# A change to a kernel

A Trainium2 kernel in raw Bass. Each change is traced through the code before it is run; then its result is given, and at the end why.

## The inputs

From the reference program:

~~~python
kernel_name = 'mk_seq_postln_d1_jaxref_r8_812c93'
~~~

The reference program's inputs, by name, type and shape:

~~~text
L0_attn_hidden_states: float32 [4, 256, 256]
L0_attn_W_in: float32 [10304, 256]
L0_attn_conv_w: float32 [6144, 4]
L0_attn_conv_b: float32 [6144]
L0_attn_dt_bias: float32 [64]
L0_attn_A_log: float32 [64]
L0_attn_D: float32 [64]
L0_attn_norm_weight: float32 [4096]
L0_attn_W_out: float32 [256, 4096]
L0_ffn_sim_matrix: float32 [256, 32]
L0_ffn_gates: float32 [32]
L0_ffn_w_q: float32 [32, 64, 256]
L0_ffn_w_k: float32 [32, 64, 256]
L0_ffn_w_v: float32 [32, 64, 256]
L0_ffn_o_weights: float32 [32, 64, 256]
~~~

## The kernel

This version passes the check below. Parts that the changes do not touch are left out, as marked.

~~~python
from contextlib import ExitStack
import concourse.bass as bass
from concourse import mybir
F32 = mybir.dt.float32
F32R = mybir.dt.float32r
BF16 = mybir.dt.bfloat16
ALU = mybir.AluOpType
ACT = mybir.ActivationFunctionType
AX_X = mybir.AxisListType.X
P = 128
BATCH, SEQ, DM = 4, 256, 256
TOK = BATCH * SEQ
NTT = TOK // P
KT = DM // P
HEADS, HD, NSTATE, GROUPS = 64, 64, 128, 8
HG = HEADS // GROUPS
PAIRS = HG // 2
GCH = HG * HD
XT = GCH // P
CONV_T = XT + 2
NT = CONV_T + XT
TAPS = 4
BLK = 3 * P
NPART = 3
HALF = TOK // 2
EPS = 1e-5
EXPERTS, EH = 32, 64
QUART = 4
EHQ = EH // QUART
TOPK = EXPERTS // 2
NEG = -3.4028234663852886e38
CONV_U = 2 * CONV_T
GATE_U = 2 * XT
UNITS = CONV_U + GATE_U
QS = BATCH * PAIRS
BESIDE = [
# ... lines 37 to 40 left out
]
Y_BUF = [0, 1, 2, 0]
SPLIT_T = 5
BIG = 1e30
MISC = ([("x0", 0), ("x1", 0), ("s", 0)]
        + [use for step in BESIDE for use in step if use[0] not in ("u", "ob")] + [("q", 3), ("oa", 3)])
MISCS = len(MISC)
MISC_AT = {use: i for i, use in enumerate(MISC)}
DT_STEPS, CS_STEPS, LN2 = 3, 29, 47
LN1, V_SEQ, V_NORM, V_EXP, V_ROUTE = 19, 28, 29, 46, 50
CONSTS = 14
def kernel_body(nc, xT, x_rows, w_in, w_dt, conv_wb, dt_bias, a_log, d_norm,
                          w_out, sim, gates, w_v, w_o, out):
    with ExitStack() as ctx:
        def sb(name, shape, dt=F32):
            return ctx.enter_context(nc.sbuf_tensor(name, shape, dt))
        def sem(name):
            return ctx.enter_context(nc.semaphore(name))
        cs_l_dram = nc.dram_tensor("cs_l_dram", (BATCH, NPART, HEADS, BLK), BF16, kind="Internal").ap()
        cs_s_dram = nc.dram_tensor("cs_s_dram", (BATCH, NPART, HEADS, SEQ), BF16, kind="Internal").ap()
# ... lines 61 to 64 left out
        w_lo = sb("w_lo", [P, NT, KT, P], F32R)
        conv = [sb(f"conv{k}", [P, CONV_T * TOK]) for k in range(2)]
        gate = sb("gate", [P, XT * TOK])
        xdt = [sb(f"xdt{k}", [P, 2, GCH]) for k in range(2)]
        cs_l = [sb(f"cs_l{k}", [2 * NPART, HG, BLK], BF16) for k in range(2)]
        cs_s = [sb(f"cs_s{k}", [2 * NPART, HG, SEQ], BF16) for k in range(2)]
        mix = [sb(f"mix{k}", [P, 2, BLK]) for k in range(2)]
        score = [sb(f"score{k}", [P, BLK]) for k in range(2)]
        y = [sb(f"y{k}", [P, XT, SEQ]) for k in range(3)]
        squares = sb("squares", [P, XT, SEQ])
        sq_half = sb("sq_half", [P, 2, SEQ])
        sq_sum = sb("sq_sum", [P, SEQ])
        wo_raw = sb("wo_raw", [P, XT, DM])
        wo_nw = sb("wo_nw", [P, XT, DM])
        acc = sb("acc", [P, NTT, DM])
        res = sb("res", [P, NTT, DM])
        dt_tok = sb("dt_tok", [P, NTT, HEADS])
        ident = sb("ident", [P, P])
        ident_b = sb("ident_b", [P, P], BF16)
        above = sb("above", [P, P], BF16)
        ones = sb("ones", [P, P])
        taps_of = [sb(f"taps{k}", [P, CONV_T, TAPS + 1]) for k in range(2)]
        dnw = [sb(f"dnw{k}", [P, 2, XT]) for k in range(2)]
        dtb = sb("dtb", [HEADS, 1])
        alog = sb("alog", [HEADS, 1])
# ... lines 90 to 93 left out
        mhalf = sb("mhalf", [P, 64])
        bns = sb("bns", [P, NTT, 6])
        bna = sb("bna", [P, NTT, 2])
        lnr = sb("lnr", [P, NTT])
# ... lines 98 to 108 left out
        def head_rows(t, k, w=TOK):
            return t[0:HEADS, k * TOK:k * TOK + w]
# ... lines 111 to 121 left out
        NB = EHQ * QUART * BATCH
# ... lines 123 to 125 left out
        comb = conv[1][0:EH, 4096:4096 + TOK].rearrange("h (b t) -> h b t", b=BATCH)
        x2 = gate[:, 0:NTT * DM].rearrange("p (t d) -> p t d", t=NTT)
        def bank(name):
            return ctx.enter_context(nc.psum_tensor(name, [P, 512], F32))
        proj = [bank("proj0"), bank("proj1")]
        lmat = ctx.enter_context(nc.psum_tensor("lmat", [P, 2, 512], F32))
        yps = [bank("yps0"), bank("yps1")]
        misc = [bank("misc0"), bank("misc1")]
        x_loaded = sem("x_loaded")
        small_loaded = sem("small_loaded")
        w_loaded = sem("w_loaded")
        wo_loaded = sem("wo_loaded")
        taps_loaded = [sem("taps_loaded0"), sem("taps_loaded1")]
        dnw_loaded = [sem("dnw_loaded0"), sem("dnw_loaded1")]
        cs_stored = sem("cs_stored")
        cs_loaded = [sem("cs_loaded0"), sem("cs_loaded1")]
        res_loaded = sem("res_loaded")
        experts_loaded = sem("experts_loaded")
        out_stored = sem("out_stored")
        consts = sem("consts")
        x_hi_done = sem("x_hi_done")
        x_lo_done = sem("x_lo_done")
        w_hi_done = sem("w_hi_done")
        w_lo_done = sem("w_lo_done")
        dt_ps = sem("dt_ps")
        a_step = sem("a_step")
        v_step = sem("v_step")
        pool_step = sem("pool_step")
        proj_ready = sem("proj_ready")
        tap_done = sem("tap_done")
        conv_done = sem("conv_done")
        gate_done = sem("gate_done")
        silu_done = sem("silu_done")
        misc_ready = sem("misc_ready")
        misc_free = sem("misc_free")
        l_ready = sem("l_ready")
        exp_done = sem("exp_done")
        mix_done = sem("mix_done")
        y_ready = sem("y_ready")
        y_free = sem("y_free")
# ... lines 166 to 171 left out
        acc_done = sem("acc_done")
# ... lines 173 to 177 left out
        tap_step = sem("tap_step")
        normed = sem("normed")
        def misc_no(g, kind, b):
            return g * MISCS + MISC_AT[(kind, b)]
        def misc_bank(kind, b):
            return misc[MISC_AT[(kind, b)] % 2]
        def unit_bank(u):
            return lmat[:, u - 2 * SPLIT_T, :] if 2 * SPLIT_T <= u < CONV_U else proj[u % 2][:, :]
        def conv_tile(k, j):
            return conv[k][:, j * TOK:(j + 1) * TOK]
        block = ctx.enter_context(nc.Block())
        @block.sync
        def _(sp):
            sp.dma_start(x_raw, xT).then_inc(x_loaded, 16)
            sp.dma_start(wdt[:, :, :], w_dt).then_inc(small_loaded, 16)
            sp.dma_start(dtb[:, :], dt_bias).then_inc(small_loaded, 16)
            sp.dma_start(alog[:, :], a_log).then_inc(small_loaded, 16)
            sp.dma_start(w_raw[:, 0:NT * KT * P], w_in[0]).then_inc(w_loaded, 16)
            for k in range(2):
                sp.dma_start(taps_of[k][:, :, :], conv_wb[k]).then_inc(taps_loaded[k], 16)
            sp.dma_start(dnw[0][:, :, :], d_norm[0]).then_inc(dnw_loaded[0], 16)
            sp.dma_start(simw[:, :, :], sim).then_inc(small_loaded, 16)
            sp.dma_start(sig[:, :], gates).then_inc(small_loaded, 16)
            sp.dma_start(wo_raw[:, :, :], w_out[0]).then_inc(wo_loaded, 16)
            sp.dma_start(res[:, :, :], x_rows).then_inc(res_loaded, 16)
            sp.wait_ge(w_lo_done, 2)
            sp.dma_start(w_raw[:, 0:NT * KT * P], w_in[1]).then_inc(w_loaded, 16)
            sp.wait_ge(v_step, CS_STEPS)
            for b in range(BATCH):
                sp.dma_start(cs_l_dram[b].rearrange("k h l -> h k l"), part_l[:, b]).then_inc(cs_stored, 16)
                sp.dma_start(cs_s_dram[b].rearrange("k h l -> h k l"), neg_s[:, b]).then_inc(cs_stored, 16)
            sp.wait_ge(cs_stored, 2 * 16 * BATCH)
            sp.wait_ge(consts, CONSTS)
            def load_cs(g, b):
                h = slice(HG * g, HG * g + HG) if isinstance(g, int) else bass.ds(HG * g, HG)
                sp.dma_start(cs_l[b % 2][0:NPART, :, :], cs_l_dram[b, :, h, :]).then_inc(cs_loaded[b % 2], 16)
                sp.dma_start(cs_s[b % 2][NPART:2 * NPART, :, :], cs_s_dram[b, :, h, :]) \
                    .then_inc(cs_loaded[b % 2], 16)
            load_cs(0, 0)
            load_cs(0, 1)
            def step(g, k, weights, next_group):
                def turn_cs(b):
                    if b < 2 or next_group:
                        sp.wait_ge(l_ready, QS * g + PAIRS * (b + 1))
                        if b < 2:
                            load_cs(g, b + 2)
                        else:
                            load_cs(g + 1, b - 2)
                turn_cs(0)
                if weights:
                    sp.wait_ge(conv_done, CONV_U * (g + 1))
                    sp.dma_start(taps_of[k][:, :, :], conv_wb[g + 2]).then_inc(taps_loaded[k], 16)
                    sp.wait_ge(w_lo_done, 2 * g + 4)
                    sp.dma_start(w_raw[:, 0:NT * KT * P], w_in[g + 2]).then_inc(w_loaded, 16)
                if next_group:
                    sp.wait_ge(gated, 1 + BATCH * g)
                    sp.dma_start(dnw[1 - k][:, :, :], d_norm[g + 1]).then_inc(dnw_loaded[1 - k], 16)
                    sp.wait_ge(wo_scaled, g + 1)
                    sp.dma_start(wo_raw[:, :, :], w_out[g + 1]).then_inc(wo_loaded, 16)
                for b in range(1, BATCH):
                    turn_cs(b)
# ... lines 239 to 250 left out
            for t in range(NTT):
                sp.wait_ge(normed, t + 1)
                sp.dma_start(out_rows[:, t, :], x2[:, t, :]).then_inc(out_stored, 16)
            sp.wait_ge(out_stored, 16 * NTT)
        @block.tensor
        def _(pe):
            def unit(n, u):
                j, half = (u // 2, u % 2) if u < CONV_U else \
                    (CONV_T + (u - CONV_U) % XT, (u - CONV_U) // XT)
                if u == 0:
                    pe.wait_ge(w_lo_done, 2 * n + 1)
                if u == 2 * SPLIT_T:
                    pe.wait_ge(w_lo_done, 2 * n + 2)
                if u in (0, 1):
                    if not (isinstance(n, int) and n == 0):
                        pe.wait_ge(gate_done, GATE_U * n - 1 + u)
                elif u < 2 * SPLIT_T:
                    pe.wait_ge(conv_done, CONV_U * n + u - 1)
                elif u < CONV_U:
                    if not (isinstance(n, int) and n == 0):
                        pe.wait_ge(mix_done, QS * n + 1)
                elif u < CONV_U + 2:
                    pe.wait_ge(conv_done, CONV_U * n + u - CONV_U + 2 * SPLIT_T - 1)
                else:
                    pe.wait_ge(gate_done, GATE_U * n + u - CONV_U - 1)
                parts = [(w, x, k) for k in range(KT) for w, x in ((w_hi, x_hi), (w_hi, x_lo), (w_lo, x_hi))]
                for i, (w, x, k) in enumerate(parts):
                    mm = pe.matmul(unit_bank(u), lhsT=w[:, j, k, :],
                                   rhs=x[:, k, half * HALF:(half + 1) * HALF],
                                   start=(i == 0), stop=(i == len(parts) - 1))
                mm.then_inc(proj_ready, 1)
            def misc_wait(g, kind, b):
                pe.wait_ge(misc_free, misc_no(g, kind, b) + 1)
            def turn(g, k, b, c):
                if b == 0 and c == 0:
                    pe.wait_ge(silu_done, 3 * g + 3)
                misc_wait(g, f"x{c}", b)
                for j in range(XT):
                    mm = pe.transpose(misc_bank(f"x{c}", b)[:, j * P:(j + 1) * P],
                                      conv_tile(k, j)[:, b * SEQ + c * P:b * SEQ + (c + 1) * P], ident[:, :])
                mm.then_inc(misc_ready, 1)
            def scores(g, k, b):
                misc_wait(g, "s", b)
                bt, ct = conv_tile(k, XT), conv_tile(k, XT + 1)
                t0 = b * SEQ
                pe.matmul(misc_bank("s", b)[:, 0:SEQ], lhsT=bt[:, t0:t0 + P], rhs=ct[:, t0:t0 + SEQ],
                          start=True, stop=True)
                pe.matmul(misc_bank("s", b)[:, SEQ:BLK], lhsT=bt[:, t0 + P:t0 + SEQ],
                          rhs=ct[:, t0 + P:t0 + SEQ], start=True, stop=True).then_inc(misc_ready, 1)
            def differences(g, q):
                b, p = q // PAIRS, q % PAIRS
                if p == 0:
                    pe.wait_ge(cs_loaded[b % 2], 32 * (2 * g + b // 2 + 1))
                pe.wait_ge(mix_done, QS * g + q + 1)
                for i in range(2):
                    h = 2 * p + i
# ... lines 307 to 315 left out
            def mixed(g, q):
                b, p = q // PAIRS, q % PAIRS
                pe.wait_ge(mix_done, QS * g + q + 2)
                pe.wait_ge(y_free, QS * g + q + 1)
                yp = yps[q % 2]
                for i in range(2):
# ... lines 322 to 331 left out
            def sum_squares(g, b):
                misc_wait(g, "q", b)
                pe.wait_ge(sqsum_done, BATCH * g + b + 1)
                for t in range(2):
                    mm = pe.matmul(misc_bank("q", b)[:, t:t + 1], lhsT=sq_sum[:, t * P:(t + 1) * P],
                                   rhs=ones[:, 0:1], start=True, stop=True)
                mm.then_inc(misc_ready, 1)
            def project_out(g, b, t):
                if t == 0:
                    misc_wait(g, "oa", b)
                    if b == 0:
                        pe.wait_ge(wo_scaled, g + 1)
                for j in range(XT):
                    mm = pe.matmul(misc_bank("oa", b)[:, t * DM:(t + 1) * DM],
                                   lhsT=y[Y_BUF[b]][:, j, t * P:(t + 1) * P], rhs=wo_nw[:, j, :],
                                   start=(j == 0), stop=(j == XT - 1))
                if t == 1:
                    mm.then_inc(misc_ready, 1)
            def open_group(g, k):
                turn(g, k, 0, 0)
                turn(g, k, 0, 1)
                scores(g, k, 0)
                differences(g, 0)
            def step(g, k, project):
                for q in range(QS):
                    if q >= 1:
                        differences(g, q)
                        mixed(g, q - 1)
                    for what, i in BESIDE[q]:
                        if what == "u":
                            if project:
                                unit(g + 1, i)
                        elif what in ("x0", "x1"):
                            turn(g, k, i, int(what[1]))
                        elif what == "s":
                            scores(g, k, i)
                        elif what == "q":
                            sum_squares(g, i)
                        else:
                            project_out(g, i, ("oa", "ob").index(what))
                def units(first, count):
                    if project:
                        for u in range(first, first + count):
                            unit(g + 1, u)
                project_out(g, BATCH - 2, 1)
                mixed(g, QS - 1)
                units(2 * SPLIT_T, 6)
                sum_squares(g, BATCH - 1)
                units(2 * SPLIT_T + 6, 1)
                project_out(g, BATCH - 1, 0)
                units(2 * SPLIT_T + 7, 1)
                project_out(g, BATCH - 1, 1)
                units(2 * SPLIT_T + 8, 2)
                if project:
                    open_group(g + 1, 1 - k)
# ... lines 387 to 408 left out
            for t in range(NTT):
                pe.wait_ge(tail_v, LN1 + t)
                if t % 2 == 0 and t >= 4:
                    pe.wait_ge(tail_a, t // 2 - 1)
# ... lines 413 to 423 left out
            mm.then_inc(tail_pe, 1)
            pe.wait_ge(tail_v, V_SEQ)
            for k in range(KT):
                pe.matmul(yps[1][0:BATCH, 0:EXPERTS], lhsT=seqT[:, k, :], rhs=simw[:, k, :],
# ... lines 428 to 434 left out
            mm.then_inc(tail_pe, 1)
            pe.wait_ge(tail_v, V_ROUTE)
            for w in range(2):
                mm = pe.matmul(yps[0][:, 16 + w * BATCH:16 + (w + 1) * BATCH],
                               lhsT=small[:, 12 + 4 * w:16 + 4 * w, :], rhs=ident[0:BATCH, 0:BATCH],
                               start=True, stop=True)
            mm.then_inc(tail_pe, 1)
            pe.wait_ge(tail_v, V_ROUTE + 2)
            pe.wait_ge(experts_loaded, 16 * 2 * QUART)
            for w, src, dst in ((0, wv_sb, misc[0]), (1, wo_sb, misc[1])):
# ... lines 445 to 450 left out
            for b in range(BATCH):
# ... lines 452 to 459 left out
                if b == 1:
                    pe.wait_ge(tail_v, V_ROUTE + 3)
                    for bb in range(BATCH):
                        for k in range(KT):
                            mm = pe.transpose(lmat[0:EH, bb // 2, (bb % 2) * DM + k * P:(bb % 2) * DM + (k + 1) * P],
                                              woT[:, k, :, bb], ident[:, :])
                    mm.then_inc(wo_turned, 1)
            pe.wait_ge(tail_v, V_ROUTE + 4)
            for t in range(NTT):
                pe.wait_ge(tail_a, BATCH + 2 + t // 2)
                if t >= 2:
                    pe.wait_ge(tail_v, V_ROUTE + 4 + t - 1)
                b = t // 2
                pe.matmul(yps[t % 2][:, 0:DM], lhsT=comb[:, b, (t % 2) * P:(t % 2 + 1) * P],
                          rhs=wo_b[:, b, :], start=True, stop=True).then_inc(tail_pe, 1)
        @block.scalar
        def _(act):
            def split_hi(n, part):
                lo, hi = (0, SPLIT_T) if part == 0 else (SPLIT_T, NT)
                act.wait_ge(w_loaded, 16 * n + 16)
                if not (isinstance(n, int) and n == 0):
                    act.wait_ge(proj_ready, UNITS * n - (UNITS - 2 * SPLIT_T if part == 0 else 0))
                act.activation(w_hi[:, lo:hi, :, :].rearrange("p t k c -> p (t k c)"),
                               w_raw[:, lo * KT * P:hi * KT * P], ACT.Copy).then_inc(w_hi_done, 1)
            def first_tap(n, k, u, loads):
                j, half = u // 2, u % 2
                if u == 0 and not (isinstance(n, int) and n < 1):
                    act.wait_ge(gated, 1 + BATCH * (n - 1))
                if u == 0:
                    act.wait_ge(taps_loaded[k], 16 * (loads + 1))
                act.wait_ge(proj_ready, UNITS * n + u + 1)
                act.activation(conv_tile(k, j)[:, half * HALF:(half + 1) * HALF], unit_bank(u), ACT.Identity,
                               bias=taps_of[k][:, j, TAPS:TAPS + 1],
                               scale=taps_of[k][:, j, TAPS - 1:TAPS]).then_inc(tap_done, 1)
            def silu(n, k, i):
                act.wait_ge(conv_done, CONV_U * n + 4 * (i + 1))
                v = conv[k][:, 2 * i * TOK:2 * (i + 1) * TOK]
                act.activation(v, v, ACT.Silu).then_inc(silu_done, 1)
            def gate_unit(n, u):
                half, j = u // XT, u % XT
                if j == 0:
                    if not (isinstance(n, int) and n == 0):
                        act.wait_ge(gated, 1 + BATCH * (n - 1) + 2 * half + 2)
                    elif half == 0:
                        act.wait_ge(cs_stored, 2 * 16 * BATCH)
                act.wait_ge(proj_ready, UNITS * n + CONV_U + u + 1)
                act.activation(gate[:, j * TOK + half * HALF:j * TOK + (half + 1) * HALF],
                               proj[u % 2][:, :], ACT.Silu).then_inc(gate_done, 1)
            def silus_and_gates(n, k, last):
                if last is not None:
                    square(*last)
                gate_unit(n, 0)
                gate_unit(n, 1)
                silu(n, k, 0)
                gate_unit(n, 2)
                gate_unit(n, 3)
                silu(n, k, 1)
                gate_unit(n, 4)
                gate_unit(n, 5)
                silu(n, k, 2)
                gate_unit(n, 6)
                gate_unit(n, 7)
            def square(g, b):
                act.wait_ge(gated, 1 + BATCH * g + b + 1)
                act.activation(squares[:, :, :], y[Y_BUF[b]][:, :, :], ACT.Square).then_inc(sq_done, 1)
            def step(turn, k, project, split):
                g = 2 * turn + k
                def first_taps(q):
                    for what, u in BESIDE[q]:
                        if what == "u" and project:
                            first_tap(g + 1, 1 - k, u, turn + k)
                for q in range(QS):
                    b, p = q // PAIRS, q % PAIRS
                    if q >= 1:
                        first_taps(q - 1)
                    act.wait_ge(l_ready, QS * g + q + 1)
                    act.activation(lmat[:, :, 0:BLK], lmat[:, :, 0:BLK], ACT.Exp, scale=-1.0).then_inc(exp_done, 1)
                    if p == 1 and b >= 1:
                        square(g, b - 1)
                    if q == 5 and project:
                        split_hi(g + 1, 1)
                    if q == 15 and split:
                        split_hi(g + 2, 0)
                first_taps(QS - 1)
                if project:
                    for u in range(2 * SPLIT_T, CONV_U):
                        first_tap(g + 1, 1 - k, u, turn + k)
                    silus_and_gates(g + 1, 1 - k, (g, BATCH - 1))
                else:
                    square(g, BATCH - 1)
            act.wait_ge(x_loaded, 16)
            act.activation(x_hi[:, :, :], x_raw, ACT.Copy).then_inc(x_hi_done, 1)
            split_hi(0, 0)
            split_hi(0, 1)
            act.wait_ge(dt_ps, 2)
            act.wait_ge(small_loaded, 16 * 5)
            for half in range(2):
                cols = slice(half * HALF, (half + 1) * HALF)
                act.activation(sp_abs[:, cols], proj[half][0:HEADS, :], ACT.Abs, bias=dtb[:, :]) \
                    .then_inc(a_step, 1)
            act.wait_ge(a_step, 2)
            act.activation(sp_abs, sp_abs, ACT.Exp, scale=-1.0).then_inc(a_step, 1)
            act.activation(neg_a[:, :], alog[:, :], ACT.Exp).then_inc(a_step, 1)
            act.wait_ge(a_step, 4)
            act.activation(sp_abs, sp_abs, ACT.Ln, bias=1.0).then_inc(a_step, 1)
            act.activation(simsq[:, :, :], simw[:, :, :], ACT.Square).then_inc(a_step, 1)
            act.activation(sig[:, :], sig[:, :], ACT.Sigmoid).then_inc(a_step, 1)
            for u in range(CONV_U):
                first_tap(0, 0, u, 0)
            silus_and_gates(0, 0, None)
            split_hi(1, 0)
            with act.Fori(0, (GROUPS - 2) // 2) as i:
                step(i, 0, True, True)
                step(i, 1, True, True)
            step(GROUPS // 2 - 1, 0, True, False)
            step(GROUPS // 2 - 1, 1, False, False)
            for b in range(BATCH):
                act.wait_ge(tail_pe, b + 1)
                act.activation(x1T[:, :, b * SEQ:(b + 1) * SEQ],
                               proj[b % 2][:, :].rearrange("p (k t) -> p k t", k=KT), ACT.Copy).then_inc(tail_a, 1)
            act.wait_ge(tail_v, V_EXP)
            act.activation(small[:, 9, :], small[:, 8, :], ACT.Exp).then_inc(a_step, 1)
            act.wait_ge(tail_pe, 8)
# ... lines 583 to 587 left out
        @block.vector
        def _(dve):
            steps = [0]
            def chain(ins):
                steps[0] += 1
                ins.then_inc(v_step, 1)
                dve.wait_ge(v_step, steps[0])
            def taps(n, k, u):
                j, half = u // 2, u % 2
                dve.wait_ge(tap_done, CONV_U * n + u + 1)
                src = unit_bank(u).rearrange("p (b t) -> p b t", t=SEQ)
                dst = conv_tile(k, j)[:, half * HALF:(half + 1) * HALF].rearrange("p (b t) -> p b t", t=SEQ)
                for s in range(1, TAPS):
                    ins = dve.scalar_tensor_tensor(
                        out=dst[:, :, s:SEQ], in0=src[:, :, 0:SEQ - s], scalar=taps_of[k][:, j, TAPS - 1 - s:TAPS - s],
                        in1=dst[:, :, s:SEQ], op0=ALU.mult, op1=ALU.add)
                    if s < TAPS - 1:
                        ins.then_inc(tap_step, 1)
                        dve.wait_ge(tap_step, (TAPS - 2) * (CONV_U * n + u) + s)
                    else:
                        ins.then_inc(conv_done, 1)
            def take_x(g, b, c):
                dve.wait_ge(misc_ready, misc_no(g, f"x{c}", b) + 1)
                src = misc_bank(f"x{c}", b)[:, :].rearrange("p (h c) -> p h c", h=HG)
                h0 = bass.ds(HG * g, HG) if not isinstance(g, int) else slice(HG * g, HG * g + HG)
                dts = dt_tok[:, 2 * b + c, h0].unsqueeze(2).to_broadcast([P, HG, HD])
                dve.tensor_tensor(xdt[b % 2][:, c, :].rearrange("p (h c) -> p h c", h=HG), src, dts,
                                  ALU.mult).then_inc(misc_free, 1)
            def take_score(g, b):
                dve.wait_ge(misc_ready, misc_no(g, "s", b) + 1)
                dve.tensor_copy(score[b % 2][:, :], misc_bank("s", b)[:, 0:BLK]).then_inc(misc_free, 1)
            def mixing(g, q):
                b = q // PAIRS
                if q % PAIRS == 0:
                    dve.wait_ge(misc_free, misc_no(g, "s", b) + 3)
                dve.wait_ge(exp_done, QS * g + q + 1)
                dve.tensor_tensor(mix[q % 2][:, :, :], lmat[:, :, 0:BLK],
                                  score[b % 2][:, :].unsqueeze(1).to_broadcast([P, 2, BLK]),
                                  ALU.mult).then_inc(mix_done, 1)
            def take_y(g, k, q):
                b, p = q // PAIRS, q % PAIRS
                dve.wait_ge(y_ready, QS * g + q + 1)
                ins = dve.scalar_tensor_tensor(
                    out=y[Y_BUF[b]][:, p, :], in0=conv_tile(k, p)[:, b * SEQ:(b + 1) * SEQ], scalar=dnw[k][:, 0, p:p + 1],
                    in1=yps[q % 2][:, 0:SEQ], op0=ALU.mult, op1=ALU.add)
                ins.then_inc(y_free, 1)
            def take_var(g, b):
                dve.wait_ge(misc_ready, misc_no(g, "q", b) + 1)
                dve.tensor_scalar(var[b % 2][:, :], misc_bank("q", b)[:, 0:2], 1.0 / GCH, EPS,
                                  ALU.mult, ALU.add).then_inc(misc_free, 1)
            def take_out(g, b):
                dve.wait_ge(misc_ready, misc_no(g, "oa", b) + 1)
                dve.wait_ge(rstd_done, BATCH * g + b + 1)
                dve.wait_ge(acc_done, BATCH * g + b + 1)
                for t in range(2):
                    a = acc[:, 2 * b + t, :]
                    ins = dve.scalar_tensor_tensor(out=a, in0=misc_bank("oa", b)[:, t * DM:(t + 1) * DM],
                                                   scalar=rstd[b % 2][:, t:t + 1], in1=a,
                                                   op0=ALU.mult, op1=ALU.add)
                    ins.then_inc(acc_done if t == 0 else misc_free, 1)
            def step(turn, k, project):
                g = 2 * turn + k
                dve.wait_ge(dnw_loaded[k], 16 * (turn + 1))
                def all_taps(q):
                    for what, u in BESIDE[q]:
                        if what == "u" and project:
                            taps(g + 1, 1 - k, u)
                def take(q):
                    for what, b in BESIDE[q]:
                        if what in ("x0", "x1"):
                            take_x(g, b, int(what[1]))
                        elif what == "s":
                            take_score(g, b)
                        elif what == "q":
                            take_var(g, b)
                        elif what == "ob":
                            take_out(g, b)
                for q in range(QS):
                    mixing(g, q)
                    if q >= 1:
                        take_y(g, k, q - 1)
                        take(q - 1)
                        all_taps(q - 1)
                all_taps(QS - 1)
                take(QS - 1)
                take_y(g, k, QS - 1)
                if project:
                    for u in range(2 * SPLIT_T, CONV_U):
                        taps(g + 1, 1 - k, u)
                take_out(g, BATCH - 2)
                take_var(g, BATCH - 1)
                take_out(g, BATCH - 1)
                if project:
                    open_group(g + 1)
            def open_group(g):
                take_x(g, 0, 0)
                take_x(g, 0, 1)
                take_score(g, 0)
            dve.memset(acc[:, :, :], 0.0).then_inc(acc_done, BATCH)
            dve.memset(mean_w[:, :], 1.0 / SEQ).then_inc(misc_free, 2)
            dve.memset(mhalf[:, :], -0.5).then_inc(mix_done, 1)
            dve.wait_ge(consts, CONSTS)
            dve.tensor_copy(ident_b[:, :], ident[:, :])
            dve.memset(top[:, :, :], 0.0).then_inc(y_free, 2)
            dve.wait_ge(a_step, 2)
            dve.wait_ge(small_loaded, 16 * 5)
            for half in range(2):
                chain(dve.tensor_scalar(dt_T[:, half * HALF:(half + 1) * HALF], proj[half][0:HEADS, :],
                                        dtb[:, :], 0.0, ALU.add, ALU.max))
            dve.wait_ge(a_step, 5)
            chain(dve.tensor_tensor(dt_T, dt_T, sp_abs, ALU.add))
            chain(dve.tensor_scalar(abar, dt_T, neg_a[:, :], None, ALU.mult))
            dve.wait_ge(consts, CONSTS)
            for t in range(NTT):
                cols = slice(t * P, (t + 1) * P)
                chain(dve.tensor_tensor_scan(cs1[:, cols], ones[0:HEADS, :], abar[:, cols], 0.0,
# ... lines 704 to 722 left out
                                        -1.0, None, ALU.mult))
            assert steps[0] == CS_STEPS, steps[0]
            dve.wait_ge(dt_ps, 3)
            dve.tensor_copy(dt_tok[:, :, :].rearrange("p t h -> p (t h)"), misc[0][:, :]).then_inc(v_step, 1)
            steps[0] += 1
            dve.wait_ge(v_step, steps[0])
            for u in range(CONV_U):
                taps(0, 0, u)
            open_group(0)
            with dve.Fori(0, (GROUPS - 2) // 2) as i:
                step(i, 0, True)
                step(i, 1, True)
            step(GROUPS // 2 - 1, 0, True)
            step(GROUPS // 2 - 1, 1, False)
            tv = [0]
            def tail(ins, wait=True):
                tv[0] += 1
                ins.then_inc(tail_v, 1)
                if wait:
                    dve.wait_ge(tail_v, tv[0])
            dve.wait_ge(res_loaded, 16)
            dve.wait_ge(misc_free, GROUPS * MISCS + 2)
            tail(dve.tensor_tensor(acc[:, :, :], acc[:, :, :], res[:, :, :], ALU.add))
            for t in range(NTT):
                tail(dve.bn_stats(bns[:, t, :], acc[:, t, :]))
                tail(dve.bn_aggr(bna[:, t, :], bns[:, t, :]), wait=False)
            dve.wait_ge(tail_v, tv[0])
            tail(dve.tensor_scalar(lnv[:, :], bna[:, :, 1], EPS, None, ALU.add))
            dve.wait_ge(tail_p, 1)
            assert tv[0] + 1 == LN1
            for t in range(NTT):
                tail(dve.tensor_scalar(acc[:, t, :], acc[:, t, :], bna[:, t, 0:1], lnr[:, t:t + 1],
                                       ALU.subtract, ALU.mult), wait=False)
            dve.wait_ge(tail_pe, 5)
            tail(dve.tensor_copy(seqT[:, :, :].rearrange("p k b -> p (k b)"), yps[0][:, 0:KT * BATCH]))
            tail(dve.tensor_tensor(seqsq[:, :, :], seqT[:, :, :], seqT[:, :, :], ALU.mult))
            assert tv[0] == V_SEQ
            dve.wait_ge(tail_pe, 6)
            dve.wait_ge(a_step, 7)
# ... lines 762 to 802 left out
            for t in range(NTT):
# ... lines 804 to 808 left out
                dve.wait_ge(v_step, steps[0])
                dve.bn_aggr(bna[:, t, :], bns[:, t, :]).then_inc(v_step, 1)
                steps[0] += 1
            dve.wait_ge(v_step, steps[0])
            dve.tensor_scalar(lnv[:, :], bna[:, :, 1], EPS, None, ALU.add).then_inc(v_step, 1)
            steps[0] += 1
            assert steps[0] == LN2, steps[0]
# ... lines 816 to 820 left out
        def _(pool):
            def split_lo(n, part):
                lo, hi = (0, SPLIT_T) if part == 0 else (SPLIT_T, NT)
                pool.wait_ge(w_hi_done, 2 * n + 1 + part)
                pool.tensor_tensor(w_lo[:, lo:hi, :, :].rearrange("p t k c -> p (t k c)"),
                                   w_raw[:, lo * KT * P:hi * KT * P],
                                   w_hi[:, lo:hi, :, :].rearrange("p t k c -> p (t k c)").bitcast(F32),
                                   ALU.subtract).then_inc(w_lo_done, 1)
            def scale_out_weights(g, k, loads):
                pool.wait_ge(dnw_loaded[k], 16 * (loads + 1))
                pool.wait_ge(wo_loaded, 16 * g + 16)
                pool.tensor_tensor(wo_nw[:, :, :], wo_raw[:, :, :],
                                   dnw[k][:, 1, :].unsqueeze(2).to_broadcast([P, XT, DM]),
                                   ALU.mult).then_inc(wo_scaled, 1)
            def gate_y(g, b):
                pool.wait_ge(y_free, QS * g + PAIRS * (b + 1) + 2)
                if b % 2 == 0:
                    pool.wait_ge(gate_done, GATE_U * g + XT * (b // 2 + 1))
                gv = gate[:, :].rearrange("p (j t) -> p j t", j=XT)[:, :, b * SEQ:(b + 1) * SEQ]
                pool.tensor_tensor(y[Y_BUF[b]][:, :, :], y[Y_BUF[b]][:, :, :], gv, ALU.mult).then_inc(gated, 1)
            def sum_tiles(g, b):
                pool.wait_ge(sq_done, BATCH * g + b + 1)
                pool.tensor_tensor(sq_half[:, :, :], squares[:, 0:2, :], squares[:, 2:4, :], ALU.add) \
                    .then_inc(pool_step, 1)
                pool.wait_ge(pool_step, BATCH * g + b + 1)
                pool.tensor_tensor(sq_sum[:, :], sq_half[:, 0, :], sq_half[:, 1, :], ALU.add).then_inc(sqsum_done, 1)
            def root(g, b):
                pool.wait_ge(misc_free, misc_no(g, "q", b) + 3)
                pool.tensor_tensor(rstd[b % 2][:, :], var[b % 2][:, :], mhalf[:, 0:2], ALU.pow) \
                    .then_inc(rstd_done, 1)
            def step(turn, k, split, next_group):
                g = 2 * turn + k
                for b in range(BATCH):
                    gate_y(g, b)
                    if b >= 1:
                        root(g, b - 1)
                    sum_tiles(g, b)
                    if b == 0 and not (k == 1 and not next_group):
                        split_lo(g + 1, 1)
                if split:
                    split_lo(g + 2, 0)
                root(g, BATCH - 1)
                if next_group:
                    pool.wait_ge(misc_ready, misc_no(g, "oa", BATCH - 1) + 1)
                    scale_out_weights(g + 1, 1 - k, turn + k)
            pool.memset(ident[:, :], 0.0).then_inc(consts, 1)
            pool.memset(above[:, :], BIG).then_inc(consts, 1)
            pool.memset(ones[:, :], 1.0).then_inc(consts, 1)
            pool.memset(quarter[:, :], 0.0).then_inc(consts, 1)
# ... lines 870 to 880 left out
            pool.wait_ge(consts, CONSTS)
            pool.wait_ge(x_hi_done, 1)
            pool.tensor_tensor(x_lo[:, :, :], x_raw, x_hi[:, :, :].bitcast(F32), ALU.subtract) \
                .then_inc(x_lo_done, 1)
            split_lo(0, 0)
            split_lo(0, 1)
            pool.wait_ge(small_loaded, 16 * 5)
            scale_out_weights(0, 0, 0)
            pool.memset(small[:, :, :], 0.0).then_inc(gated, 1)
            split_lo(1, 0)
            with pool.Fori(0, (GROUPS - 2) // 2) as i:
                step(i, 0, True, True)
                step(i, 1, True, True)
            step(GROUPS // 2 - 1, 0, False, True)
            step(GROUPS // 2 - 1, 1, False, False)
            pool.wait_ge(tail_v, LN1 - 1)
            pool.tensor_tensor(lnr[:, :], lnv[:, :], mhalf[:, 0:NTT], ALU.pow).then_inc(tail_p, 1)
            pool.wait_ge(tail_v, V_NORM)
            pool.tensor_tensor(small[:, 22, :], small[:, 1, :], mhalf[0:BATCH, 0:EXPERTS], ALU.pow) \
                .then_inc(pool_step, 1)
            pool.tensor_tensor(small[:, 23, 0:1], small[:, 2, 0:1], mhalf[0:BATCH, 0:1], ALU.pow) \
                .then_inc(tail_p, 1)
            pool.wait_ge(v_step, LN2)
            pool.tensor_tensor(lnr[:, :], lnv[:, :], mhalf[:, 0:NTT], ALU.pow).then_inc(tail_p, 1)
def kernel(L0_attn_hidden_states, L0_attn_W_in, L0_attn_conv_w, L0_attn_conv_b, L0_attn_dt_bias, L0_attn_A_log,
           L0_attn_D, L0_attn_norm_weight, L0_attn_W_out, L0_ffn_sim_matrix, L0_ffn_gates, L0_ffn_w_q, L0_ffn_w_k,
# ... lines 907 to 914 left out
    def by_group(a, tiles):
        return a.reshape(GROUPS, tiles, P, *a.shape[1:])
# ... lines 917 to 922 left out
    arrays = {
# ... lines 924 to 933 left out
        "gates": np.tile(np.asarray(L0_ffn_gates).reshape(1, EXPERTS), (BATCH, 1)),
# ... lines 935 to 939 left out
    for name, a in arrays.items():
        arrays[name] = a = np.ascontiguousarray(a)
        args.append(nc.dram_tensor(name, a.shape, mybir.dt.from_np(a.dtype), kind="ExternalInput").ap())
    out = nc.dram_tensor("out", (BATCH, SEQ, DM), F32, kind="ExternalOutput").ap()
# ... lines 944 to 947 left out
~~~

## The check

Each version is built for the chip and then run in the instruction-level simulator with its race detector on. The run must end, and the outputs must be finite and agree with the reference within bounds. A version can fail by a data race, a semaphore race, a deadlock, NaN or inf, wrong values, a read of memory that it has not written, or a refusal by the build. The simulator fills memory that was never written with NaN and refuses most reads of bytes that still belong to an earlier tile. The race detector takes semaphore waits and drains, with what follows from them, as order. Queue order serves between TensorE's matmuls and transposes, except in the row-tile case below; on another engine it does not order a compute instruction's write after an earlier compute instruction's read, whatever the distance. It also counts as data races, when nothing orders them, two engines on one PSUM bank and 32-partition quadrant, reads included; two matmuls from different row tiles of one tiling mode into one bank and quadrant; and two Pool instructions in which different Q7 cores both read or both write the same 16 partitions, the cores being counted from each operand's start partition. A wait on an engine's compute instruction covers its earlier compute instructions. Most reads of SBUF or PSUM bytes last written under another tensor's name are refused, padding included.

## Change 1, to the kernel above

~~~diff
--- before.py
+++ after.py
@@ -47,7 +47,7 @@
 MISCS = len(MISC)
 MISC_AT = {use: i for i, use in enumerate(MISC)}
 DT_STEPS, CS_STEPS, LN2 = 3, 29, 47
-LN1, V_SEQ, V_NORM, V_EXP, V_ROUTE = 19, 28, 29, 46, 50
+LN1, V_SEQ, V_NORM, V_EXP, V_ROUTE = 18, 27, 28, 45, 49
 CONSTS = 14
 def kernel_body(nc, xT, x_rows, w_in, w_dt, conv_wb, dt_bias, a_log, d_norm,
                           w_out, sim, gates, w_v, w_o, out):
@@ -71,13 +71,13 @@
         mix = [sb(f"mix{k}", [P, 2, BLK]) for k in range(2)]
         score = [sb(f"score{k}", [P, BLK]) for k in range(2)]
         y = [sb(f"y{k}", [P, XT, SEQ]) for k in range(3)]
+        shifted = [sb(f"shifted{k}", [P, HALF]) for k in range(2)]
         squares = sb("squares", [P, XT, SEQ])
         sq_half = sb("sq_half", [P, 2, SEQ])
         sq_sum = sb("sq_sum", [P, SEQ])
         wo_raw = sb("wo_raw", [P, XT, DM])
         wo_nw = sb("wo_nw", [P, XT, DM])
         acc = sb("acc", [P, NTT, DM])
-        res = sb("res", [P, NTT, DM])
         dt_tok = sb("dt_tok", [P, NTT, HEADS])
         ident = sb("ident", [P, P])
         ident_b = sb("ident_b", [P, P], BF16)
@@ -139,7 +139,7 @@
         dnw_loaded = [sem("dnw_loaded0"), sem("dnw_loaded1")]
         cs_stored = sem("cs_stored")
         cs_loaded = [sem("cs_loaded0"), sem("cs_loaded1")]
-        res_loaded = sem("res_loaded")
+        acc_loaded = sem("acc_loaded")
         experts_loaded = sem("experts_loaded")
         out_stored = sem("out_stored")
         consts = sem("consts")
@@ -153,6 +153,8 @@
         pool_step = sem("pool_step")
         proj_ready = sem("proj_ready")
         tap_done = sem("tap_done")
+        old_tap = sem("old_tap")
+        mid_taps = sem("mid_taps")
         conv_done = sem("conv_done")
         gate_done = sem("gate_done")
         silu_done = sem("silu_done")
@@ -199,7 +201,7 @@
             sp.dma_start(simw[:, :, :], sim).then_inc(small_loaded, 16)
             sp.dma_start(sig[:, :], gates).then_inc(small_loaded, 16)
             sp.dma_start(wo_raw[:, :, :], w_out[0]).then_inc(wo_loaded, 16)
-            sp.dma_start(res[:, :, :], x_rows).then_inc(res_loaded, 16)
+            sp.dma_start(acc[:, :, :], x_rows).then_inc(acc_loaded, 16)
             sp.wait_ge(w_lo_done, 2)
             sp.dma_start(w_raw[:, 0:NT * KT * P], w_in[1]).then_inc(w_loaded, 16)
             sp.wait_ge(v_step, CS_STEPS)
@@ -265,12 +267,14 @@
                     if not (isinstance(n, int) and n == 0):
                         pe.wait_ge(gate_done, GATE_U * n - 1 + u)
                 elif u < 2 * SPLIT_T:
-                    pe.wait_ge(conv_done, CONV_U * n + u - 1)
+                    pe.wait_ge(mid_taps, CONV_U * n + u - 1)
+                    pe.wait_ge(old_tap, CONV_U * n + u - 1)
                 elif u < CONV_U:
                     if not (isinstance(n, int) and n == 0):
                         pe.wait_ge(mix_done, QS * n + 1)
                 elif u < CONV_U + 2:
-                    pe.wait_ge(conv_done, CONV_U * n + u - CONV_U + 2 * SPLIT_T - 1)
+                    pe.wait_ge(mid_taps, CONV_U * n + u - CONV_U + 2 * SPLIT_T - 1)
+                    pe.wait_ge(old_tap, CONV_U * n + u - CONV_U + 2 * SPLIT_T - 1)
                 else:
                     pe.wait_ge(gate_done, GATE_U * n + u - CONV_U - 1)
                 parts = [(w, x, k) for k in range(KT) for w, x in ((w_hi, x_hi), (w_hi, x_lo), (w_lo, x_hi))]
@@ -491,6 +495,13 @@
                 act.activation(conv_tile(k, j)[:, half * HALF:(half + 1) * HALF], unit_bank(u), ACT.Identity,
                                bias=taps_of[k][:, j, TAPS:TAPS + 1],
                                scale=taps_of[k][:, j, TAPS - 1:TAPS]).then_inc(tap_done, 1)
+            def oldest_tap(n, k, u):
+                if not (isinstance(n, int) and n == 0 and u < 2):
+                    act.wait_ge(conv_done, CONV_U * n + u - 1)
+                j = u // 2
+                src = unit_bank(u).rearrange("p (b t) -> p b t", t=SEQ)[:, :, 0:SEQ - TAPS + 1]
+                dst = shifted[u % 2][:, :].rearrange("p (b t) -> p b t", t=SEQ)[:, :, TAPS - 1:SEQ]
+                act.activation(dst, src, ACT.Identity, scale=taps_of[k][:, j, 0:1]).then_inc(old_tap, 1)
             def silu(n, k, i):
                 act.wait_ge(conv_done, CONV_U * n + 4 * (i + 1))
                 v = conv[k][:, 2 * i * TOK:2 * (i + 1) * TOK]
@@ -524,16 +535,22 @@
                 act.activation(squares[:, :, :], y[Y_BUF[b]][:, :, :], ACT.Square).then_inc(sq_done, 1)
             def step(turn, k, project, split):
                 g = 2 * turn + k
+                def units_of(q):
+                    return [u for what, u in BESIDE[q] if what == "u" and project]
                 def first_taps(q):
-                    for what, u in BESIDE[q]:
-                        if what == "u" and project:
-                            first_tap(g + 1, 1 - k, u, turn + k)
+                    for u in units_of(q):
+                        first_tap(g + 1, 1 - k, u, turn + k)
+                def oldest_taps(q):
+                    for u in units_of(q):
+                        oldest_tap(g + 1, 1 - k, u)
                 for q in range(QS):
                     b, p = q // PAIRS, q % PAIRS
                     if q >= 1:
                         first_taps(q - 1)
                     act.wait_ge(l_ready, QS * g + q + 1)
                     act.activation(lmat[:, :, 0:BLK], lmat[:, :, 0:BLK], ACT.Exp, scale=-1.0).then_inc(exp_done, 1)
+                    if q >= 1:
+                        oldest_taps(q - 1)
                     if p == 1 and b >= 1:
                         square(g, b - 1)
                     if q == 5 and project:
@@ -541,9 +558,11 @@
                     if q == 15 and split:
                         split_hi(g + 2, 0)
                 first_taps(QS - 1)
+                oldest_taps(QS - 1)
                 if project:
                     for u in range(2 * SPLIT_T, CONV_U):
                         first_tap(g + 1, 1 - k, u, turn + k)
+                        oldest_tap(g + 1, 1 - k, u)
                     silus_and_gates(g + 1, 1 - k, (g, BATCH - 1))
                 else:
                     square(g, BATCH - 1)
@@ -566,6 +585,7 @@
             act.activation(sig[:, :], sig[:, :], ACT.Sigmoid).then_inc(a_step, 1)
             for u in range(CONV_U):
                 first_tap(0, 0, u, 0)
+                oldest_tap(0, 0, u)
             silus_and_gates(0, 0, None)
             split_hi(1, 0)
             with act.Fori(0, (GROUPS - 2) // 2) as i:
@@ -597,15 +617,15 @@
                 dve.wait_ge(tap_done, CONV_U * n + u + 1)
                 src = unit_bank(u).rearrange("p (b t) -> p b t", t=SEQ)
                 dst = conv_tile(k, j)[:, half * HALF:(half + 1) * HALF].rearrange("p (b t) -> p b t", t=SEQ)
-                for s in range(1, TAPS):
+                for s in range(1, TAPS - 1):
                     ins = dve.scalar_tensor_tensor(
                         out=dst[:, :, s:SEQ], in0=src[:, :, 0:SEQ - s], scalar=taps_of[k][:, j, TAPS - 1 - s:TAPS - s],
                         in1=dst[:, :, s:SEQ], op0=ALU.mult, op1=ALU.add)
-                    if s < TAPS - 1:
+                    if s < TAPS - 2:
                         ins.then_inc(tap_step, 1)
-                        dve.wait_ge(tap_step, (TAPS - 2) * (CONV_U * n + u) + s)
+                        dve.wait_ge(tap_step, (TAPS - 3) * (CONV_U * n + u) + s)
                     else:
-                        ins.then_inc(conv_done, 1)
+                        ins.then_inc(mid_taps, 1)
             def take_x(g, b, c):
                 dve.wait_ge(misc_ready, misc_no(g, f"x{c}", b) + 1)
                 src = misc_bank(f"x{c}", b)[:, :].rearrange("p (h c) -> p h c", h=HG)
@@ -683,8 +703,8 @@
                 take_x(g, 0, 0)
                 take_x(g, 0, 1)
                 take_score(g, 0)
-            dve.memset(acc[:, :, :], 0.0).then_inc(acc_done, BATCH)
             dve.memset(mean_w[:, :], 1.0 / SEQ).then_inc(misc_free, 2)
+            dve.memset(bns[:, :, :], 0.0).then_inc(acc_done, BATCH)
             dve.memset(mhalf[:, :], -0.5).then_inc(mix_done, 1)
             dve.wait_ge(consts, CONSTS)
             dve.tensor_copy(ident_b[:, :], ident[:, :])
@@ -729,6 +749,7 @@
             for u in range(CONV_U):
                 taps(0, 0, u)
             open_group(0)
+            dve.wait_ge(acc_loaded, 16)
             with dve.Fori(0, (GROUPS - 2) // 2) as i:
                 step(i, 0, True)
                 step(i, 1, True)
@@ -740,9 +761,7 @@
                 ins.then_inc(tail_v, 1)
                 if wait:
                     dve.wait_ge(tail_v, tv[0])
-            dve.wait_ge(res_loaded, 16)
             dve.wait_ge(misc_free, GROUPS * MISCS + 2)
-            tail(dve.tensor_tensor(acc[:, :, :], acc[:, :, :], res[:, :, :], ALU.add))
             for t in range(NTT):
                 tail(dve.bn_stats(bns[:, t, :], acc[:, t, :]))
                 tail(dve.bn_aggr(bna[:, t, :], bns[:, t, :]), wait=False)
@@ -832,6 +851,14 @@
                 pool.tensor_tensor(wo_nw[:, :, :], wo_raw[:, :, :],
                                    dnw[k][:, 1, :].unsqueeze(2).to_broadcast([P, XT, DM]),
                                    ALU.mult).then_inc(wo_scaled, 1)
+            def add_oldest(n, k, u):
+                j, half = u // 2, u % 2
+                pool.wait_ge(mid_taps, CONV_U * n + u + 1)
+                pool.wait_ge(old_tap, CONV_U * n + u + 1)
+                dst = conv_tile(k, j)[:, half * HALF:(half + 1) * HALF] \
+                    .rearrange("p (b t) -> p b t", t=SEQ)[:, :, TAPS - 1:SEQ]
+                src = shifted[u % 2][:, :].rearrange("p (b t) -> p b t", t=SEQ)[:, :, TAPS - 1:SEQ]
+                pool.tensor_tensor(dst, dst, src, ALU.add).then_inc(conv_done, 1)
             def gate_y(g, b):
                 pool.wait_ge(y_free, QS * g + PAIRS * (b + 1) + 2)
                 if b % 2 == 0:
@@ -850,13 +877,26 @@
                     .then_inc(rstd_done, 1)
             def step(turn, k, split, next_group):
                 g = 2 * turn + k
-                for b in range(BATCH):
-                    gate_y(g, b)
-                    if b >= 1:
+                split_rest = not (k == 1 and not next_group)
+                def add_units(units):
+                    if split_rest:
+                        for u in units:
+                            add_oldest(g + 1, 1 - k, u)
+                for q in range(1, QS):
+                    add_units([u for what, u in BESIDE[q - 1] if what == "u"])
+                    b = q // PAIRS - 1
+                    if q in (9, 14):
                         root(g, b - 1)
-                    sum_tiles(g, b)
-                    if b == 0 and not (k == 1 and not next_group):
+                    if q % PAIRS == 0:
+                        gate_y(g, b)
+                    if q >= PAIRS and q % PAIRS == 1:
+                        sum_tiles(g, b)
+                    if q == 6 and split_rest:
                         split_lo(g + 1, 1)
+                gate_y(g, BATCH - 1)
+                root(g, BATCH - 2)
+                add_units(range(2 * SPLIT_T, CONV_U))
+                sum_tiles(g, BATCH - 1)
                 if split:
                     split_lo(g + 2, 0)
                 root(g, BATCH - 1)
@@ -887,6 +927,8 @@
             pool.wait_ge(small_loaded, 16 * 5)
             scale_out_weights(0, 0, 0)
             pool.memset(small[:, :, :], 0.0).then_inc(gated, 1)
+            for u in range(CONV_U):
+                add_oldest(0, 0, u)
             split_lo(1, 0)
             with pool.Fori(0, (GROUPS - 2) // 2) as i:
                 step(i, 0, True, True)
~~~

### Trace

1. Hunks, in order.
   - The tail constants each drop by one.
   - `shifted[0..1]` is added: [128, 512] F32, 2 KiB each. `res` is removed: 8*256*4 = 8 KiB per partition.
   - `res_loaded` becomes `acc_loaded`. Semaphores `old_tap` and `mid_taps` are new.
   - SP loads `x_rows` into `acc`.
   - PE's waits on `conv_done` in `unit` become waits on `mid_taps` and `old_tap`.
   - ACT gains `oldest_tap`, which reads `unit_bank(u)` and writes `shifted[u % 2]`. It is called in the prologue and in `step`.
   - DVE's `taps` runs s = 1, 2 only and ends on `mid_taps`.
   - DVE's memset of `acc` goes and a memset of `bns` carries `acc_done`. A wait on `acc_loaded` comes before the loop, and the tail add of `res` is removed.
   - Pool gains `add_oldest`, which increments `conv_done`. Its `step` is re-laid over q.

2. Tail counts. One `tail` is removed. What remains before the assert is 8*2 + 1 = 17, and `assert tv[0] + 1 == LN1` asks for 18. Pool's `pool.wait_ge(tail_v, LN1 - 1)` is then 17, the tick of `lnv`. V_SEQ is 18 - 1 + 8 + 2 = 27, which agrees. The later ones shift alike, though lines 762 to 802 are left out.

3. `acc` and `res`. Who writes `acc` before `take_out` reads it? The DMA does, and `dve.wait_ge(acc_loaded, 16)` stands before the first `step`. The removed add took its `res_loaded` wait with it, and this wait replaces it. `acc_done` still starts at BATCH = 4 through the `bns` memset. The later `bn_stats` write to `bns` on the same engine comes far behind, after waits on work that itself waited for `acc_done`. Accumulating onto x_rows gives the same sum in another order. Space shrinks by 4 KiB.

4. Numbers for units: CONV_T = 6, CONV_U = 12, GATE_U = 8, UNITS = 20, SPLIT_T = 5. Units 0..9 alternate `proj[0]` and `proj[1]`; units 10 and 11 use the two banks of `lmat`.

5. `tap_step`: for s = 1 the increment, then the wait at 1*(12n + u) + 1, one per unit. For s = 2, `mid_taps` is incremented. These counts agree.

6. Does PE overwrite a bank too early? Unit 2 waits `mid_taps` >= 1 and `old_tap` >= 1, so both readers of unit 0 are done with `proj[0]`. Unit 12 waits both at 9 and so covers unit 8; unit 13 waits both at 10 and covers unit 9. PE against its readers is ordered.

7. `shifted` reuse. `oldest_tap(u)` waits `conv_done` >= 12n + u - 1, which means Pool finished units through u - 2, the previous user of `shifted[u % 2]`. Columns 0..2 of each 256 are never written, and `add_oldest` reads only `TAPS - 1:SEQ`, 3..255. Thus no unwritten byte is read. Both operands of the Pool add are in SBUF.

8. Does the convolution come out right? The oldest tap is scaled by `taps_of[k][:, j, 0:1]` and shifted by 3, just as the removed s = 3 pass did with `TAPS - 1 - 3` = 0. Pool's `add_oldest` waits for both `mid_taps` and `old_tap` at u + 1, so `conv` holds taps s = 0, 1, 2 by then.

9. Now the bank of unit u between its two readers. ACT issues `first_tap(0, 0, 0)`, which increments `tap_done` to 1, then `oldest_tap(0, 0, 0)`, which reads `proj[0]` columns 0..252 and 256..508. DVE's `taps(0, 0, 0)` waits `tap_done` >= 1 and reads `proj[0]` as `in0`. Is there a wait that puts one after the other?
   - On ACT, the guard `not (... n == 0 and u < 2)` skips the wait altogether for u = 0.
   - On DVE, `tap_done` >= 1 covers `first_tap(0)` and what came before it on ACT, not the later `oldest_tap(0)`.
   - On DVE, the earlier waits (`consts`, `a_step`, `small_loaded`, `v_step`, `dt_ps`) cover nothing of `oldest_tap(0)`.

   Nothing orders the two.

10. Could a later unit be ordered by its `conv_done` wait? For u = 5 of the prologue, `oldest_tap` waits `conv_done` >= 4, which is units 0..3 added. `add_oldest(3)` rests on `mid_taps` >= 4, so DVE's taps for unit 3 are covered, not those for unit 5. `taps(0, 0, 5)` waits only `tap_done` >= 6. The same pair is open again.

11. In the loop, ACT runs `first_taps(q - 1)`, then the exp with `exp_done`, then `oldest_taps(q - 1)`. DVE's `mixing(g, q)` waits `exp_done` >= QS*g + q + 1 and then reaches `all_taps(q - 1)`. The exp stands before the oldest taps on ACT, so that wait covers nothing of them. The last units, 10 and 11, do the same in the `lmat` banks.

12. Is a pair of reads a fault? The Trainium skill's page on PSUM says that two engines on one bank and quadrant at once collide, reads against reads included, with wrong data for the readers. The check counts this as a data race. Both accesses span all 128 partitions of one bank, so every quadrant is shared. The old kernel kept only DVE on the bank after `first_tap`, with `tap_done` between them.

13. Deadlock, briefly. In the prologue, PE unit 2 needs `old_tap` 1 and `mid_taps` 1; ACT's unit 2 needs `conv_done` 1, which Pool gives after both. Pool's work before that (`split_lo(0, *)`, `scale_out_weights`) waits on loads and ACT splits already issued. In `step` at q = 5, Pool adds units of BESIDE[4] before `sum_tiles(g, 0)`, and ACT issues those oldest taps before `square(g, 0)`; no circle shows. The BESIDE table is left out, so whether BESIDE[15] holds a unit cannot be read.

14. The forecast follows from steps 9 to 12. ACT's `oldest_tap(u)` and DVE's `taps(u)` should read the same PSUM bank and quadrants with no wait between them, from unit 0 onward and on any schedule. Counts, space and operands otherwise hold, so a data race on a PSUM bank is expected first.

Verdict before the run: it fails with a data race (chance of passing: 4 in 100).

### Result

The version failed with a data race.

~~~text
PsumBankConflict: PSUM bank conflict (core 0): DVE READ(proj0) and the earlier Activation READ(proj0) both use PSUM bank 0, partitions 0-31, and nothing orders them: the earlier instruction is Activation instruction #12 and engine DVE is only synchronized with Activation instructions through #11.
Prior Instruction I-2715 : ACT Activation out=[dt.float32@shifted0_set+3:[[512, 128], [256, 2], [1, 253]]] in=[dt.float32@proj0_set:[[512, 128], [256, 2], [1, 253]], 0, dt.float32@taps0_set:[[30, 128], [1, 1]], 0] func=ActivationFunctionType.Identity  update:S[old_tap]++1
Current Instruction I-3541 : DVE TensorScalarPtr wait:S[tap_done]>=1 out=[dt.float32@conv0_set+1:[[6144, 128], [256, 2], [1, 255]]] in=[dt.float32@proj0_set:[[512, 128], [256, 2], [1, 255]], dt.float32@taps0_set+2:[[30, 128], [1, 1]], dt.float32@conv0_set+1:[[6144, 128], [256, 2], [1, 255]]] op0=AluOpType.mult reverse0=False op1=AluOpType.add reverse1=False apply_transpose=False is_tensor_scalar_addr=False is_scalar_tensor_tensor=True is_tensor_tensor_scan=False negate_second_output=False  update:S[tap_step]++1
~~~

## Trying a fix

Step 9 found this pair: Activation #12, which increments `old_tap`, reads proj0, and DVE's first tap read waits only `tap_done` >= 1, hence synchronization through #11. A wait in `taps` on `old_tap` for the same unit orders every call, those of steps 10 and 11 included.

~~~diff
--- before.py
+++ after.py
@@ -616,4 +616,5 @@
                 j, half = u // 2, u % 2
                 dve.wait_ge(tap_done, CONV_U * n + u + 1)
+                dve.wait_ge(old_tap, CONV_U * n + u + 1)
                 src = unit_bank(u).rearrange("p (b t) -> p b t", t=SEQ)
                 dst = conv_tile(k, j)[:, half * HALF:(half + 1) * HALF].rearrange("p (b t) -> p b t", t=SEQ)
~~~

Both Activation reads of a bank now precede both DVE reads, in `proj` and `lmat` alike. The count is the one Pool already waits for. The new edge closes no visible circle: `oldest_tap(u)` needs Pool only through unit u - 2, and the exp that `mixing` needs is issued first. The risk is the re-laid Pool order against the left-out BESIDE table, such as `sum_tiles(g, 2)` before `root(g, 1)`. A pass is likelier than not. Chance of passing: 77 in 100.

The patched version deadlocked.

~~~text
DeadlockException: Deadlock detected!
simulate(): machine quiescent with 38 timeline(s) still parked — deadlock:
  Core 0: DVE waits for PL, PL waits for DVE.
  The program has branches, so an instruction said to be still to come may never run.
  Core 0: DVE is stuck at I-3881 (EventSemaphore, just before kernel.py:665): rstd_done (Sem141) is 1 and must be >= 2. PL 
~~~

### A second try, on top of the first

The first fault no longer shows: the run passed the proj0 pair and reached a deadlock which that fault hid. DVE stands in `take_out(0, 1)`, since `BATCH * g + b + 1` = 2; `rstd_done` is 1, so only `root(0, 0)` is done. The message is cut where Pool's place would follow. Change 1 put `root(g, 1)` at q = 14, behind `add_units` of BESIDE[13]. Those adds wait for `mid_taps`, but DVE issues `take(q - 1)` before `all_taps(q - 1)`. Likely ("ob", 1) lies in a step no later than 13 whose units, or those behind it, Pool awaits first. A repair in Pool's queue must put `root(g, 1)` before the adds of the step that holds ("ob", 1). Testing BESIDE for that entry gives the place without assuming its number. `root(g, 0)` was reached at 9 and stays.

~~~diff
--- before.py
+++ after.py
@@ -885,7 +885,9 @@
                             add_oldest(g + 1, 1 - k, u)
                 for q in range(1, QS):
+                    if ("ob", 1) in BESIDE[q - 1]:
+                        root(g, 1)
                     add_units([u for what, u in BESIDE[q - 1] if what == "u"])
                     b = q // PAIRS - 1
-                    if q in (9, 14):
+                    if q == 9:
                         root(g, b - 1)
                     if q % PAIRS == 0:
~~~

Pool now supplies `rstd_done` 2 before it waits on taps that DVE issues after `take_out(g, 1)`, so this circle opens. `root(g, 1)` needs only `take_var(g, 1)`, which must come before that output in any case, and still runs once per group. Risks are the left-out table, a sum-of-squares buffer rewritten by `sum_tiles(g, 2)` before PE's read is known done, and shifted counts in the left-out tail. A pass is the likelier outcome. Chance of passing: 76 in 100.

The patched version passed the check.

The pass confirms both repairs together in the simulator; the patched version was not run on a chip. They cure the faults, giving up the overlap of `taps` with `oldest_tap` on a unit. The `tap_done` wait in `taps` is now redundant. The second try rests on the left-out BESIDE table: its "must" holds if the step with `("ob", 1)` has units. If only later steps up to 13 have them, `root(g, 1)` need only stand before the adds of those.

## Why change 1 failed

The first rule stands in the check and on the Trainium skill's PSUM page: two engines on one bank and quadrant conflict, reads against reads included. The original kernel had no second ACT read after `first_tap`, so `tap_done` was enough. A chip would be harmed whenever the two overlap: the page measures ScalarE-read with VectorE-read raising `PSUM_COLLISION`, and colliding readers mostly getting wrong data.

The second rule is that a wait holds back all that its engine issues after it. Two queues lock when each wait stands ahead of the work that the other awaits. Before the change Pool had no direct wait on DVE's taps ahead of `root(g, 1)`. The change put such waits into Pool's queue ahead of `root(g, 1)`, while DVE kept its outputs ahead of its taps. Pool's place is cut from the message; that it stood at such a wait is inferred from the two queues and from the pass once `root(g, 1)` was moved ahead. The circle is of program order and would hang a chip too.

The trace in hindsight. Step 9 decided the first fault; steps 10 and 11 extend it to later units, which the message does not show. Recounted: 17 tail ticks before the assert, V_SEQ 27, banks freed for unit 12 at 9, and the wait of the first try at 12n + u + 1, one `old_tap` increment per unit.

The patched version's pass, in the simulator, supports steps 2 and 3, whose lines no try touched. Step 13 looked at the prologue and at q = 5. The place to test was q = 14, where Pool's adds stand before `root(g, 1)`: DVE's `take_out(g, 1)` waits `rstd_done` ahead of later `taps`. Whether that closes a circle could not be read from the printed lines, and the first try's run showed that there is one, so the step's "no circle shows" did not clear the program of a deadlock. The first try's wait is no part of the circle that the message names, DVE and Pool alone.

To carry over. When a second PSUM read is added on the producer's engine after its semaphore increment, check that a wait orders that last read against the other engine's accesses, one way round or the other, even where both only read the bank. When work moves to another engine, compare the order of the waits in both queues at every step, not at one.
